# A change to a kernel

A Trainium2 kernel in Tile for eight cores. Each change is traced through the code before it is run; then its result is given, and at the end why.

## The inputs

From the reference program:

~~~python
kernel_name = 'mk_seq_postln_d1_jaxref_r8_811099'
~~~

The reference program's inputs, by name, type and shape, before any split over the cores:

~~~text
L0_attn_x: bfloat16 [8, 512, 128]
L0_attn_proj_mat: bfloat16 [8, 128]
L0_attn_Wq: bfloat16 [128, 128]
L0_attn_bq: bfloat16 [128]
L0_attn_Wk: bfloat16 [128, 128]
L0_attn_bk: bfloat16 [128]
L0_attn_Wv: bfloat16 [128, 128]
L0_attn_bv: bfloat16 [128]
L0_attn_Wo: bfloat16 [128, 128]
L0_attn_bo: bfloat16 [128]
L0_ffn_W1: bfloat16 [8, 128, 512]
L0_ffn_b1: bfloat16 [8, 512]
L0_ffn_W2: bfloat16 [8, 512, 128]
L0_ffn_b2: bfloat16 [8, 128]
L0_ffn_Wr: bfloat16 [128, 8]
L0_ffn_br: bfloat16 [8]
~~~

## The kernel

This version passes the check below.

~~~python
import contextlib
import math
import concourse.bass as bass
import concourse.tile as tile
from concourse import mybir
F32 = mybir.dt.float32
F16 = mybir.dt.float16
BF16 = mybir.dt.bfloat16
I16 = mybir.dt.int16
ALU = mybir.AluOpType
ACTF = mybir.ActivationFunctionType
ENG = mybir.EngineType
MAGIC = 12582912.0
TURN = 65536.0
P_SCALE = 4096.0
Q_SCALE = TURN / (2.0 * math.pi * math.sqrt(8.0)) / P_SCALE
EPS = 1e-5
def input_shard_spec():
    return {"L0_attn_x": (("core_a", "core_b", "hbm"), None, None)}
def kernel(tc, ins, outs):
    nc = tc.nc
    out = outs[0]
    I = {k.split("_", 1)[1]: v for k, v in ins.items()}
    groups = [list(range(8))]
    es = contextlib.ExitStack()
    with es:
        cp = es.enter_context(tc.sbuf_pool(name="const", bufs=1))
        fp = es.enter_context(tc.sbuf_pool(name="feat", bufs=3))
        wp = es.enter_context(tc.sbuf_pool(name="work", bufs=2))
        hp = es.enter_context(tc.sbuf_pool(name="hid", bufs=8))
        pf = es.enter_context(tc.psum_pool(name="pf", bufs=2))
        kpools = contextlib.ExitStack()
        pk = kpools.enter_context(tc.psum_pool(name="pk", bufs=2))
        psm = kpools.enter_context(tc.psum_pool(name="pks", bufs=1))
        x_sb = cp.tile([128, 4, 128], BF16, name="x_sb")
        nc.sync.dma_start(out=x_sb[:], in_=I["attn_x"][0].rearrange("(p t) d -> p t d", t=4))
        w_sb = cp.tile([128, 4, 128], BF16, name="w_sb")
        nc.scalar.dma_start(out=w_sb[:, 0, :], in_=I["attn_Wk"][:, :])
        prep = cp.tile([64, 128], BF16, name="prep")
        nc.sync.dma_start(out=prep[:], in_=I["attn_proj_mat"][:, :].unsqueeze(0).broadcast_to([8, 8, 128]))
        nc.scalar.preload_act_table_set("silu_and_others")
        ident = cp.tile([128, 128], BF16, name="ident")
        nc.gpsimd.memset(ident[:], 1.0)
        nc.gpsimd.affine_select(out=ident[:], in_=ident[:], pattern=[[-1, 128]], compare_op=ALU.is_equal, fill=0.0, base=0, channel_multiplier=1)
        rows = cp.tile([1, 4, 128], BF16, name="rows")
        nc.gpsimd.dma_start(out=rows[:, 0, :], in_=I["attn_bk"][:].unsqueeze(0))
        mask = cp.tile([64, 8], F32, name="mask")
        nc.gpsimd.memset(mask[:], P_SCALE)
        nc.gpsimd.affine_select(out=mask[:], in_=mask[:], pattern=[[-8, 8]], compare_op=ALU.is_ge, fill=0.0, base=0, channel_multiplier=1)
        nc.gpsimd.affine_select(out=mask[:], in_=mask[:], pattern=[[8, 8]], compare_op=ALU.is_ge, fill=0.0, base=7, channel_multiplier=-1)
        for i, n in ((2, "attn_bv"), (1, "attn_bq"), (3, "attn_bo")):
            nc.gpsimd.dma_start(out=rows[:, i, :], in_=I[n][:].unsqueeze(0))
        for i, n in ((1, "attn_Wv"), (2, "attn_Wq"), (3, "attn_Wo")):
            nc.sync.dma_start(out=w_sb[:, i, :], in_=I[n][:, :])
        w1 = cp.tile([128, 8, 512], BF16, name="w1")
        w1r = cp.tile([127, 8, 512], BF16, name="w1r")
        w2 = cp.tile([128, 8, 4, 128], BF16, name="w2")
        b2 = cp.tile([8, 128], BF16, name="b2")
        wr = cp.tile([128, 8], BF16, name="wr")
        wr16 = cp.tile([128, 8], F16, name="wr16")
        wrr = cp.tile([128, 8], BF16, name="wrr")
        nc.gpsimd.memset(wrr[:], 0.0)
        nc.sync.dma_start(out=wr[0:127], in_=I["ffn_Wr"][0:127, :])
        nc.sync.dma_start(out=wr[127:128], in_=I["ffn_br"][:].unsqueeze(0))
        nc.sync.dma_start(out=wrr[0:127], in_=I["ffn_Wr"][127:128, :].broadcast_to([127, 8]))
        nc.sync.dma_start(out=w1[0:127], in_=I["ffn_W1"][:, 0:127, :].rearrange("e d h -> d e h"))
        nc.sync.dma_start(out=w1r[:], in_=I["ffn_W1"][:, 127, :].unsqueeze(0).broadcast_to([127, 8, 512]))
        nc.sync.dma_start(out=w1[127:128], in_=I["ffn_b1"][:, :].unsqueeze(0))
        nc.sync.dma_start(out=w2[:], in_=I["ffn_W2"][:, :, :].rearrange("e (p c) d -> p e c d", c=4))
        nc.sync.dma_start(out=b2[:], in_=I["ffn_b2"][:, :])
        kT = cp.tile([65, 2, 512], F16, name="kT")
        qT = cp.tile([65, 2, 512], F16, name="qT")
        bdp = cp.tile([65, 8, 128], BF16, name="bdp")
        ones = cp.tile([1, 512], BF16, name="ones")
        nc.vector.memset(bdp[64:65], MAGIC)
        nc.vector.memset(ones[:], 1.0)
        nc.vector.memset(kT[64:65], 1.0)
        nc.gpsimd.memset(qT[64:65], 1.0)
        mhalf = cp.tile([128, 128], F16, name="mhalf")
        nc.gpsimd.memset(mhalf[:], -0.5)
        pw = cp.tile([128, 1], F32, name="pw")
        nc.gpsimd.memset(pw[:], -0.5)
        x1T = cp.tile([128, 4, 128], F16, name="x1T")
        nc.gpsimd.memset(x1T[:], 1.0)
        kvpad = cp.tile([128, 2, 4, 4, 32], F16, name="kvpad")
        nc.gpsimd.memset(kvpad[:].rearrange("p a b c d -> p (a b c d)"), 0.0)
        ident16 = cp.tile([128, 128], F16, name="ident16")
        nc.gpsimd.tensor_copy(out=ident16[:], in_=ident[:])
        xT = cp.tile([128, 4, 128], BF16, name="xT")
        wT = cp.tile([128, 4, 128], BF16, name="wT")
        xTf = xT[:].rearrange("p t q -> p (t q)")
        v_sb = cp.tile([128, 4, 128], F16, name="v_sb")
        m8 = cp.tile([128, 4, 8], F32, name="m8")
        sin_s = 2.0 * math.pi / TURN
        half_s = math.pi / TURN
        def sines(ps, n, s_out, u_out, sq):
            w = ps[:].bitcast(I16).rearrange("p (n two) -> p n two", two=2)[:, :, 0]
            hs = wp.tile([128, 1024], F16, name="hs", tag="hs", bufs=4)
            nc.scalar.activation(hs[:, 0:n], w, ACTF.Sin, scale=half_s)
            nc.scalar.activation(s_out, w, ACTF.Sin, scale=sin_s)
            sq.tensor_tensor(out=u_out, in0=hs[:, 0:n], in1=hs[:, 0:n], op=ALU.mult)
        def new_feat():
            return fp.tile([128, 2048], F16, name="fs", tag="fs"), fp.tile([128, 2048], F16, name="fu", tag="fu")
        def project(tgt, wi, ri, lo, hi, first, pool, tag):
            n = hi - lo
            for a in range(2):
                ps = pool.tile([64, 512], F32, name="pj", tag=tag)
                nc.tensor.matmul(ps[:, 0:n], wT[:, wi, 64 * a : 64 * a + 64], xTf[:, lo:hi], start=True, stop=False)
                nc.tensor.matmul(ps[:, 0:n], rows[:, ri, 64 * a : 64 * a + 64], ones[:, 0:n], start=False, stop=True)
                if first and a == 0:
                    nc.scalar.activation(tgt[0:64, a, lo:hi], ps[:, 0:n], ACTF.Copy, scale=Q_SCALE)
                else:
                    nc.vector.tensor_scalar(out=tgt[0:64, a, lo:hi], in0=ps[:, 0:n], scalar1=Q_SCALE, scalar2=None, op0=ALU.mult)
        with tc.manual_schedule(engines={ENG.PE, ENG.Activation}):
            pt = psm.tile([128, 4, 128], BF16, name="pt", tag="misc")
            for t in range(4):
                nc.tensor.transpose(pt[:, t, :], x_sb[:, t, :], ident[:])
            pt2 = psm.tile([128, 4, 128], BF16, name="pt2", tag="kv")
            nc.tensor.transpose(pt2[:, 0, :], w_sb[:, 0, :], ident[:])
            nc.vector.tensor_copy(out=xT[:, 0:1, :], in_=pt[:, 0:1, :])
            nc.scalar.copy(out=wT[:, 0, :], in_=pt2[:, 0, :])
            for j in range(8):
                if j % 3 != 2:
                    nc.vector.tensor_scalar(out=bdp[0:64, j, :], in0=prep[:], scalar1=mask[:, j : j + 1], scalar2=None, op0=ALU.mult)
                else:
                    nc.scalar.activation(bdp[0:64, j, :], prep[:], ACTF.Copy, scale=mask[:, j : j + 1])
            project(kT, 0, 0, 0, 128, True, pk, "kf")
            nc.vector.tensor_copy(out=xT[:, 1:4, :], in_=pt[:, 1:4, :])
            KF = [new_feat() for _ in range(3)]
            KF.append(None)
            def kmm(ps, t, a, hh):
                nc.tensor.matmul(ps, kT[:, a, 128 * t : 128 * t + 128], bdp[:, 4 * hh : 4 * hh + 4, :], start=True, stop=True)
            def kunit(u):
                ps = pk.tile([128, 1024], F32, name="ps", tag="kf")
                for hh in range(2):
                    kmm(ps[:, 512 * hh : 512 * hh + 512], u // 2, u % 2, hh)
                return ps
            def ksines(u, ps):
                if u // 2 == 3 and u % 2 == 0:
                    KF[3] = new_feat()
                sl = slice(1024 * (u % 2), 1024 * (u % 2) + 1024)
                sines(ps, 1024, KF[u // 2][0][:, sl], KF[u // 2][1][:, sl], nc.vector)
            u0 = []
            for hh in range(2):
                ps = pf.tile([128, 512], F32, name="psf", tag="f")
                kmm(ps[:], 0, 0, hh)
                u0.append(ps)
            KP = {1: kunit(1)}
            for hh in range(2):
                sl = slice(512 * hh, 512 * hh + 512)
                sines(u0[hh], 512, KF[0][0][:, sl], KF[0][1][:, sl], nc.vector)
            for i in (1, 2, 3):
                nc.tensor.transpose(pt2[:, i, :], w_sb[:, i, :], ident[:])
            nc.vector.tensor_copy(out=wT[:, 1:4, :], in_=pt2[:, 1:4, :])
            project(kT, 0, 0, 128, 512, False, pf, "f")
            KP[2] = kunit(2)
            ksines(1, KP[1])
            pv = psm.tile([128, 4, 128], F32, name="pv", tag="misc")
            for t in range(4):
                nc.tensor.matmul(pv[:, t, :], xT[:, t, :], wT[:, 1, :], start=True, stop=False, skip_group_check=True)
                nc.tensor.matmul(pv[:, t, :], ones[:, 0:128], rows[:, 2, :], start=False, stop=True, skip_group_check=True)
            nc.vector.tensor_copy(out=v_sb[:], in_=pv[:])
            kv = psm.tile([128, 2, 128], F32, name="kv", tag="kv")
            warm = psm.tile([128, 512], F32, name="warm", tag="misc")
            def kvmm(u):
                t, a = u // 2, u % 2
                if a == 0:
                    nc.tensor.matmul(kv[:, 0, :], mhalf[:], v_sb[:, t, :], start=(t == 0), stop=False, skip_group_check=True)
                for h in range(8 * a, 8 * a + 8):
                    for c, f in ((0, KF[t][1]), (1, KF[t][0])):
                        nc.tensor.matmul(kv[:, c, 8 * h : 8 * h + 8], f[:, 128 * h : 128 * h + 128], v_sb[:, t, 8 * h : 8 * h + 8],
                                         start=False, stop=(u == 7 or u == 6), skip_group_check=True)
            def qmm(t, q):
                ps = pf.tile([128, 512], F32, name="psf", tag="f")
                for j in range(4):
                    nc.tensor.matmul(ps[:, 128 * j : 128 * j + 128], bdp[:, 4 * (q % 2) + j, :], qT[:, q // 2, 128 * t : 128 * t + 128], start=True, stop=True)
                return ps
            F = [None] * 4
            P = {}
            for u in range(8):
                if u >= 1 and u + 2 < 8:
                    KP[u + 2] = kunit(u + 2)
                if u >= 1 and u + 1 < 8:
                    ksines(u + 1, KP[u + 1])
                if u == 2:
                    project(qT, 2, 1, 0, 512, False, pf, "f")
                if u == 6:
                    for q in range(2):
                        P[0, q] = qmm(0, q)
                if u >= 3:
                    for k in range(3):
                        nc.tensor.matmul(warm[:], mhalf[:], KF[u // 2][0][:, 1024 * (u % 2) : 1024 * (u % 2) + 512], start=True, stop=True)
                kvmm(u)
        nc.vector.tensor_tensor(out=wr16[:], in0=wr[:], in1=wrr[:], op=ALU.subtract)
        for e in range(0, 8, 2):
            nc.vector.tensor_tensor(out=w1[0:127, e : e + 2], in0=w1[0:127, e : e + 2], in1=w1r[:, e : e + 2], op=ALU.subtract)
        kvc = cp.tile([128, 128], F16, name="kvc")
        for c, sc in ((0, 4.0 / 128), (1, 1.0 / 128)):
            dst = bass.AP(tensor=kvpad[:].tensor, offset=kvpad[:, c, 0, 0, 0:8].offset, ap=[kvpad[:].ap[0], [128, 4], [40, 4], [1, 8]])
            nc.vector.tensor_scalar(out=dst, in0=kv[:, c, :].rearrange("p (g j d) -> p g j d", g=4, j=4), scalar1=sc, scalar2=None, op0=ALU.mult)
        nc.vector.tensor_scalar(out=kvc[:], in0=kv[:, 0, :], scalar1=4.0 / 128, scalar2=None, op0=ALU.mult)
        kpools.close()
        pz_pool = es.enter_context(tc.psum_pool(name="pz", bufs=2))
        pe_pool = es.enter_context(tc.psum_pool(name="pe", bufs=2))
        psa = es.enter_context(tc.psum_pool(name="psa", bufs=1))
        def qsines(t, q):
            sl = slice(512 * q, 512 * q + 512)
            sines(P[t, q], 512, F[t][0][:, sl], F[t][1][:, sl], nc.vector if t < 2 else nc.gpsimd)
        def ln_stats(src):
            st = wp.tile([128, 6], F32, name="st")
            mv = wp.tile([128, 2], F32, name="mv")
            rs = wp.tile([128, 1], F32, name="rs")
            nc.vector.bn_stats(out=st[:], in_=src)
            nc.vector.bn_aggr(out=mv[:], in_=st[:])
            nc.gpsimd.tensor_scalar(out=rs[:], in0=mv[:, 1:2], scalar1=EPS, scalar2=None, op0=ALU.add)
            nc.gpsimd.tensor_tensor(out=rs[:], in0=rs[:], in1=pw[:], op=ALU.pow)
            return mv, rs
        def ln_apply(dst, src, mv, rs):
            nc.vector.tensor_scalar(out=dst, in0=src, scalar1=mv[:, 0:1], scalar2=rs[:], op0=ALU.subtract, op1=ALU.mult)
        X1, R, RT = {}, {}, {}
        def attend(t):
            fs, fu = F[t]
            po = psa.tile([128, 128], F32, name="po", tag="att")
            for j in range(4):
                for c, f in ((0, fu), (1, fs)):
                    for g in range(4):
                        h = 4 * g + j
                        nc.tensor.matmul(po[32 * g : 32 * g + 32, :], kvpad[:, c, g, j, :], f[:, 128 * h : 128 * h + 128],
                                         start=(j == 0 and c == 0), stop=False, skip_group_check=True)
            for g in range(4):
                nc.tensor.matmul(po[32 * g : 32 * g + 32, :], kvc[:, 32 * g : 32 * g + 32], mhalf[:], start=False, stop=True, skip_group_check=True)
            yield
            oT = wp.tile([128, 128], F16, name="oT")
            nc.vector.tensor_copy(out=oT[:], in_=po[:])
            py = psa.tile([128, 128], F32, name="py", tag="att")
            nc.tensor.matmul(py[:], xT[:, t, :], ident[:], start=True, stop=False)
            nc.tensor.matmul(py[:], ones[:, 0:128], rows[:, 3, :], start=False, stop=False)
            nc.tensor.matmul(py[:], oT[:], wT[:, 3, :], start=False, stop=True)
            yield
            mv, rs = ln_stats(py[:])
            yield
            yield
            x1 = wp.tile([128, 128], F16, name="x1", bufs=3)
            X1[t] = x1
            ln_apply(x1[:], py[:], mv, rs)
            pT = psa.tile([128, 128], F16, name="pT", tag="att")
            nc.tensor.transpose(pT[:], x1[:], ident16[:])
            yield
            nc.vector.tensor_copy(out=x1T[0:127, t, :], in_=pT[0:127, :])
            pl = psa.tile([128, 8], F32, name="pl", tag="att")
            nc.tensor.matmul(pl[:], x1T[:, t, :], wr16[:], start=True, stop=True)
            yield
            lg = wp.tile([128, 8], F32, name="lg")
            nc.vector.tensor_copy(out=lg[:], in_=pl[:])
            nc.vector.max(out=m8[:, t, :], in_=lg[:])
            nb = wp.tile([128, 1], F32, name="nb")
            nc.vector.tensor_scalar(out=nb[:], in0=m8[:, t, 0:1], scalar1=m8[:, t, 1:2], scalar2=-0.5, op0=ALU.add, op1=ALU.mult)
            th = wp.tile([128, 8], F32, name="th")
            nc.scalar.activation(th[:], lg[:], ACTF.Tanh, bias=nb[:])
            mk = wp.tile([128, 8], F32, name="mk")
            nc.vector.tensor_scalar(out=mk[:], in0=lg[:], scalar1=m8[:, t, 1:2], scalar2=0.5, op0=ALU.is_ge, op1=ALU.mult)
            yield
            r = wp.tile([128, 8], F16, name="r")
            R[t] = r
            nc.vector.scalar_tensor_tensor(out=r[:], in0=th[:], scalar=1.0, in1=mk[:], op0=ALU.add, op1=ALU.mult)
            prT = psa.tile([8, 128], F16, name="prT", tag="att")
            nc.tensor.transpose(prT[:], r[:], ident16[:])
            yield
            rT = wp.tile([8, 128], F16, name="rT")
            RT[t] = rT
            nc.vector.tensor_copy(out=rT[:], in_=prT[:])
            yield
        PZ, HT, PE_, SC = {}, {}, {}, {}
        def w1mm(t, e):
            pz = pz_pool.tile([128, 512], F32, name="pz", tag="pz")
            for c in range(4):
                lw = w1[:, e, :].rearrange("p (h c) -> p c h", c=4)[:, c, :]
                nc.tensor.matmul(pz[:, 128 * c : 128 * c + 128], lw, x1T[:, t, :], start=True, stop=True)
            PZ[t, e] = pz
        def relu(t, e):
            ht = hp.tile([128, 4, 128], BF16, name="ht", tag="ht")
            if e % 2 == 0 and not (t > 1 and e == 4):
                nc.vector.tensor_scalar(out=ht[:].rearrange("p a b -> p (a b)"), in0=PZ[t, e][:], scalar1=0.0, scalar2=None, op0=ALU.max)
            else:
                nc.scalar.activation(ht[:].rearrange("p a b -> p (a b)"), PZ[t, e][:], ACTF.Relu)
            HT[t, e] = ht
        def w2mm(t, e):
            if e % 4 == 0:
                PE_[t, e // 4] = pe_pool.tile([128, 4, 128], F32, name="pe", tag="pe")
            for c in range(4):
                nc.tensor.matmul(PE_[t, e // 4][:, e % 4, :], HT[t, e][:, c, :], w2[:, e, c, :], start=(c == 0), stop=(c == 3), skip_group_check=True)
        def weigh(t, half):
            sc = wp.tile([128, 4, 128], BF16, name="sc", tag="sc", bufs=3)
            nc.vector.tensor_tensor(out=sc[:], in0=PE_[t, half][:], in1=R[t][:, 4 * half : 4 * half + 4].unsqueeze(2).broadcast_to([128, 4, 128]), op=ALU.mult)
            SC[t, half] = sc
        def finish(t):
            weigh(t, 1)
            py = psa.tile([128, 128], F32, name="py2", tag="fin")
            nc.tensor.matmul(py[:], ident16[:], X1[t][:], start=True, stop=False)
            nc.tensor.matmul(py[:], RT[t][:], b2[:], start=False, stop=False)
            for e4 in range(4):
                nc.tensor.matmul(py[:], ident[:], SC[t, 0][:, e4, :], start=False, stop=False)
            yield
            for e4 in range(4):
                nc.tensor.matmul(py[:], ident[:], SC[t, 1][:, e4, :], start=False, stop=(e4 == 3))
            yield
            mv, rs = ln_stats(py[:])
            yield
            yield
            y = wp.tile([128, 128], BF16, name="y")
            ln_apply(y[:], py[:], mv, rs)
            every = cp.tile([128, 8, 128], BF16, name=f"every{t}")
            with tc.collective(replica_groups=groups, shared_outs=[every[:]], sems=1) as cc:
                (recv,) = cc.sems
                inc = cc.remote_dma_broadcast_einops(every[:], y[:], remote_sem=recv, repeat="R p f -> S p R f")
                cc.wait_inc(recv, inc, acquire=[every[:]])
            nc.sync.dma_start(out=out[:, :, :].rearrange("r (p t) d -> p t r d", t=4)[:, t], in_=every[:])
            yield
        def go(gen):
            if gen is not None:
                next(gen, None)
        def keep_warm(t, q):
            pw_ = psa.tile([128, 512], F32, name="warmq", tag="fin")
            for k in range(2):
                nc.tensor.matmul(pw_[:], mhalf[:], F[t][0][:, 512 * q : 512 * q + 512], start=True, stop=True)
        with tc.manual_schedule(engines={ENG.PE, ENG.Activation, ENG.DVE}):
            F[0] = new_feat()
            F[1] = new_feat()
            att = {0: attend(0)}
            for q in range(4):
                qsines(0, q)
                P[(0, q + 2) if q < 2 else (1, q - 2)] = qmm(0, q + 2) if q < 2 else qmm(1, q - 2)
                keep_warm(0, q)
            go(att[0])
            for q in range(4):
                go(att[0])
                qsines(1, q)
                if q < 2:
                    P[1, q + 2] = qmm(1, q + 2)
                elif q == 2:
                    F[2] = new_feat()
                    P[2, 0] = qmm(2, 0)
                if q < 2:
                    keep_warm(1, q)
            go(att[0])
            w1mm(0, 0)
            go(att[0])
            P[2, 1] = qmm(2, 1)
            qsines(2, 0)
            fin = None
            for t in range(4):
                if t < 3:
                    att[t + 1] = attend(t + 1)
                nxt = att.get(t + 1)
                f_next = t + 2 if t < 2 else None
                for i in range(8):
                    if i < 7:
                        w1mm(t, i + 1)
                    elif t < 3:
                        w1mm(t + 1, 0)
                    relu(t, i)
                    if i == 0 or (t == 0 and i == 1):
                        go(att[t])
                    if f_next and i in (0, 2, 4):
                        qsines(f_next, i // 2 + 1)
                    if f_next and i in (0, 2):
                        P[f_next, i // 2 + 2] = qmm(f_next, i // 2 + 2)
                    if t == 0 and i == 4:
                        F[3] = new_feat()
                        P[3, 0] = qmm(3, 0)
                    if t == 0 and i == 6:
                        qsines(3, 0)
                        P[3, 1] = qmm(3, 1)
                    if i > 0:
                        w2mm(t, i - 1)
                    elif t > 0:
                        w2mm(t - 1, 7)
                    if i in (1, 2, 3, 4, 5):
                        go(fin)
                    go(nxt)
                    if i == 5:
                        weigh(t, 0)
                fin = finish(t)
            w2mm(3, 7)
            for _ in range(5):
                go(fin)
~~~

## The check

Each version is built for the chip and then run in the instruction-level simulator with its race detector on. The run must end, and the outputs must be finite and agree with the reference within bounds. A version can fail by a data race, a semaphore race, a deadlock, NaN or inf, wrong values, a read of memory that it has not written, or a refusal by the build. The simulator fills memory that was never written with NaN and refuses most reads of bytes that still belong to an earlier tile. Tile gives a tile its slot at its first write; tiles of one tag take their slots in the order in which the code first writes them, while other ready work may be reordered; a deadlock over slots is found when the kernel is built.

## Change 1, to the kernel above

~~~diff
--- before.py
+++ after.py
@@ -15,6 +15,23 @@
 P_SCALE = 4096.0
 Q_SCALE = TURN / (2.0 * math.pi * math.sqrt(8.0)) / P_SCALE
 EPS = 1e-5
+ORDER = """
+sh00:A sh01:A sq00:D ss00:A sq01:G ss01:A ps02:P wm00:P sh02:A ps03:P wm01:P sh03:A sq02:D ss02:A sq03:D ss03:A ps12:P wm02:P
+sh12:A ps10:P po0:P sh10:A sq12:D wm03:P ss12:A sq10:D ss10:A oT0:D ps11:P py0:P wm12:P sh11:A bn0:D ps13:P ag0:D wm10:P ss11:A
+sq11:D ad0:G pw0:G sh13:A wm11:P ps23:P ss13:A lg0:D sq13:G m80:D x10:D sh23:A mk0:D ps21:P nb0:D pT0:P wm13:P th0:A sq23:D x1T0:A
+po1:P sh21:A r0:D ss23:A rB00:P sq21:D rB01:P ss21:A oT1:D ps22:P xr00:D py1:P prT0:P sh22:A ps32:P xr01:D w100:P rT0:A w102:P
+ss22:A sq22:G re00:D res0:P w105:P re02:A ps20:P bn1:D w200:P re05:A ag1:D w107:P ad1:G w101:P sh20:A pw1:G re07:D w205:P re01:A
+w104:P sq20:G w202:P lg1:D re04:D ss20:A w103:P w106:P sh32:A w207:P m81:D x11:D w201:P re03:A nb1:D po2:P sq32:G mk1:D re06:D
+th1:A ss32:A w203:P r1:D oT2:D w206:P w204:P py2:P pT1:P b20:D rB10:P bn2:D x1T1:A rB11:P a20:D ag2:D ps30:P xr10:D d20:G ad2:G
+ps31:P p20:G sh30:A prT1:P xr11:D w111:P pw2:G rT1:A w113:P ss30:A re11:D w116:P sq30:G re13:A ps33:P y0:D w112:P re16:A lg2:D
+w114:P m82:D x12:D res1:P sh33:A w213:P re14:D w216:P re12:A w115:P sq33:G mk2:D pT2:P nb2:D w214:P sh31:A re15:D w117:P x1T2:A
+w110:P th2:A re17:D w212:P sq31:G ss31:A w215:P w211:P re10:A r2:D rB20:P ss33:A rB21:P xr20:D w210:P w217:P po3:P xr21:D b21:D
+w123:P oT3:D w126:P a21:D re23:A w124:P d21:G re26:D py3:P p21:G prT2:P re24:A w125:P bn3:D rT2:A w120:P y1:D re25:A w121:P ag3:D
+re20:D res2:P ad3:G w224:P re21:A pw3:G w122:P w225:P re22:D w127:P w221:P re27:A w226:P lg3:D m83:D w223:P x13:D w220:P nb3:D
+mk3:D pT3:P w222:P th3:A x1T3:D w227:P r3:D rB31:P b22:D prT3:P rB30:P a22:D xr31:D rT3:A d22:G p22:G xr30:D w136:P w134:P re36:A
+y2:D w130:P re34:D res3:P re30:A w131:P w236:P re31:D w132:P w137:P re32:A w234:P re37:D w135:P w231:P re35:A w133:P w237:P re33:D
+w230:P w232:P w235:P w233:P b23:D a23:D d23:G p23:G y3:D
+"""
 def input_shard_spec():
     return {"L0_attn_x": (("core_a", "core_b", "hbm"), None, None)}
 def kernel(tc, ins, outs):
@@ -57,40 +74,43 @@
         w2 = cp.tile([128, 8, 4, 128], BF16, name="w2")
         b2 = cp.tile([8, 128], BF16, name="b2")
         wr = cp.tile([128, 8], BF16, name="wr")
-        wr16 = cp.tile([128, 8], F16, name="wr16")
-        wrr = cp.tile([128, 8], BF16, name="wrr")
-        nc.gpsimd.memset(wrr[:], 0.0)
-        nc.sync.dma_start(out=wr[0:127], in_=I["ffn_Wr"][0:127, :])
-        nc.sync.dma_start(out=wr[127:128], in_=I["ffn_br"][:].unsqueeze(0))
-        nc.sync.dma_start(out=wrr[0:127], in_=I["ffn_Wr"][127:128, :].broadcast_to([127, 8]))
+        nc.sync.dma_start(out=wr[:], in_=I["ffn_Wr"][:, :])
+        brb = cp.tile([128, 8], BF16, name="brb")
+        nc.sync.dma_start(out=brb[:], in_=I["ffn_br"][:].unsqueeze(0).broadcast_to([128, 8]))
+        bocol = cp.tile([128, 1], BF16, name="bocol")
+        nc.gpsimd.dma_start(out=bocol[:], in_=I["attn_bo"][:].unsqueeze(1), allow_slow_non_contiguous=True)
         nc.sync.dma_start(out=w1[0:127], in_=I["ffn_W1"][:, 0:127, :].rearrange("e d h -> d e h"))
         nc.sync.dma_start(out=w1r[:], in_=I["ffn_W1"][:, 127, :].unsqueeze(0).broadcast_to([127, 8, 512]))
         nc.sync.dma_start(out=w1[127:128], in_=I["ffn_b1"][:, :].unsqueeze(0))
         nc.sync.dma_start(out=w2[:], in_=I["ffn_W2"][:, :, :].rearrange("e (p c) d -> p e c d", c=4))
         nc.sync.dma_start(out=b2[:], in_=I["ffn_b2"][:, :])
-        kT = cp.tile([65, 2, 512], F16, name="kT")
-        qT = cp.tile([65, 2, 512], F16, name="qT")
-        bdp = cp.tile([65, 8, 128], BF16, name="bdp")
+        kT = cp.tile([128, 2, 512], F16, name="kT")
+        qT = cp.tile([128, 2, 512], F16, name="qT")
+        bdp = cp.tile([128, 8, 128], BF16, name="bdp")
         ones = cp.tile([1, 512], BF16, name="ones")
-        nc.vector.memset(bdp[64:65], MAGIC)
+        nc.vector.memset(bdp[64:128], MAGIC / 64)
         nc.vector.memset(ones[:], 1.0)
-        nc.vector.memset(kT[64:65], 1.0)
-        nc.gpsimd.memset(qT[64:65], 1.0)
+        nc.vector.memset(kT[64:128], 1.0)
+        nc.gpsimd.memset(qT[64:128], 1.0)
         mhalf = cp.tile([128, 128], F16, name="mhalf")
         nc.gpsimd.memset(mhalf[:], -0.5)
         pw = cp.tile([128, 1], F32, name="pw")
         nc.gpsimd.memset(pw[:], -0.5)
-        x1T = cp.tile([128, 4, 128], F16, name="x1T")
-        nc.gpsimd.memset(x1T[:], 1.0)
+        x1t = cp.tile([128, 4, 128], F16, name="x1t")
+        nc.gpsimd.memset(x1t[:], 1.0)
         kvpad = cp.tile([128, 2, 4, 4, 32], F16, name="kvpad")
         nc.gpsimd.memset(kvpad[:].rearrange("p a b c d -> p (a b c d)"), 0.0)
-        ident16 = cp.tile([128, 128], F16, name="ident16")
-        nc.gpsimd.tensor_copy(out=ident16[:], in_=ident[:])
+        cen = cp.tile([128, 128], BF16, name="cen")
+        nc.gpsimd.tensor_scalar(out=cen[:], in0=ident[:], scalar1=-1.0 / 128, scalar2=None, op0=ALU.add)
+        xin = cp.tile([128, 136], F16, name="xin")
+        nc.gpsimd.tensor_copy(out=xin[:, 0:128], in_=ident[:])
+        ident16 = xin[:, 0:128]
+        woT = cp.tile([128, 136], F16, name="woT")
+        bo16 = cp.tile([1, 136], F16, name="bo16")
         xT = cp.tile([128, 4, 128], BF16, name="xT")
         wT = cp.tile([128, 4, 128], BF16, name="wT")
         xTf = xT[:].rearrange("p t q -> p (t q)")
         v_sb = cp.tile([128, 4, 128], F16, name="v_sb")
-        m8 = cp.tile([128, 4, 8], F32, name="m8")
         sin_s = 2.0 * math.pi / TURN
         half_s = math.pi / TURN
         def sines(ps, n, s_out, u_out, sq):
@@ -151,7 +171,8 @@
                 sines(u0[hh], 512, KF[0][0][:, sl], KF[0][1][:, sl], nc.vector)
             for i in (1, 2, 3):
                 nc.tensor.transpose(pt2[:, i, :], w_sb[:, i, :], ident[:])
-            nc.vector.tensor_copy(out=wT[:, 1:4, :], in_=pt2[:, 1:4, :])
+            nc.vector.tensor_copy(out=wT[:, 1:3, :], in_=pt2[:, 1:3, :])
+            nc.vector.tensor_copy(out=woT[:, 0:128], in_=pt2[:, 3, :])
             project(kT, 0, 0, 128, 512, False, pf, "f")
             KP[2] = kunit(2)
             ksines(1, KP[1])
@@ -160,8 +181,12 @@
                 nc.tensor.matmul(pv[:, t, :], xT[:, t, :], wT[:, 1, :], start=True, stop=False, skip_group_check=True)
                 nc.tensor.matmul(pv[:, t, :], ones[:, 0:128], rows[:, 2, :], start=False, stop=True, skip_group_check=True)
             nc.vector.tensor_copy(out=v_sb[:], in_=pv[:])
+            pw3 = psm.tile([128, 24], F32, name="pw3", tag="misc")
+            nc.tensor.matmul(pw3[:, 0:8], cen[:], wr[:], start=True, stop=True)
+            nc.vector.tensor_copy(out=xin[:, 128:136], in_=pw3[:, 0:8])
+            pw4 = psm.tile([128, 24], F32, name="pw4", tag="misc")
+            nc.vector.tensor_copy(out=bo16[:, 0:128], in_=rows[:, 3, :])
             kv = psm.tile([128, 2, 128], F32, name="kv", tag="kv")
-            warm = psm.tile([128, 512], F32, name="warm", tag="misc")
             def kvmm(u):
                 t, a = u // 2, u % 2
                 if a == 0:
@@ -170,12 +195,16 @@
                     for c, f in ((0, KF[t][1]), (1, KF[t][0])):
                         nc.tensor.matmul(kv[:, c, 8 * h : 8 * h + 8], f[:, 128 * h : 128 * h + 128], v_sb[:, t, 8 * h : 8 * h + 8],
                                          start=False, stop=(u == 7 or u == 6), skip_group_check=True)
+            def router_fold():
+                nc.tensor.matmul(pw4[:, 0:8], w_sb[:, 3, :], xin[:, 128:136], start=True, stop=True)
+                nc.tensor.matmul(pw4[0:1, 8:16], bocol[:], xin[:, 128:136], start=True, stop=True)
+                nc.vector.tensor_copy(out=woT[:, 128:136], in_=pw4[:, 0:8])
+                nc.vector.tensor_copy(out=bo16[:, 128:136], in_=pw4[0:1, 8:16])
             def qmm(t, q):
                 ps = pf.tile([128, 512], F32, name="psf", tag="f")
                 for j in range(4):
                     nc.tensor.matmul(ps[:, 128 * j : 128 * j + 128], bdp[:, 4 * (q % 2) + j, :], qT[:, q // 2, 128 * t : 128 * t + 128], start=True, stop=True)
                 return ps
-            F = [None] * 4
             P = {}
             for u in range(8):
                 if u >= 1 and u + 2 < 8:
@@ -187,11 +216,12 @@
                 if u == 6:
                     for q in range(2):
                         P[0, q] = qmm(0, q)
+                if u == 2:
+                    router_fold()
+                    warm = psm.tile([128, 512], F32, name="warm", tag="misc")
                 if u >= 3:
-                    for k in range(3):
-                        nc.tensor.matmul(warm[:], mhalf[:], KF[u // 2][0][:, 1024 * (u % 2) : 1024 * (u % 2) + 512], start=True, stop=True)
+                    nc.tensor.matmul(warm[:], mhalf[:], KF[u // 2][0][:, 1024 * (u % 2) : 1024 * (u % 2) + 512], start=True, stop=True)
                 kvmm(u)
-        nc.vector.tensor_tensor(out=wr16[:], in0=wr[:], in1=wrr[:], op=ALU.subtract)
         for e in range(0, 8, 2):
             nc.vector.tensor_tensor(out=w1[0:127, e : e + 2], in0=w1[0:127, e : e + 2], in1=w1r[:, e : e + 2], op=ALU.subtract)
         kvc = cp.tile([128, 128], F16, name="kvc")
@@ -200,187 +230,183 @@
             nc.vector.tensor_scalar(out=dst, in0=kv[:, c, :].rearrange("p (g j d) -> p g j d", g=4, j=4), scalar1=sc, scalar2=None, op0=ALU.mult)
         nc.vector.tensor_scalar(out=kvc[:], in0=kv[:, 0, :], scalar1=4.0 / 128, scalar2=None, op0=ALU.mult)
         kpools.close()
-        pz_pool = es.enter_context(tc.psum_pool(name="pz", bufs=2))
-        pe_pool = es.enter_context(tc.psum_pool(name="pe", bufs=2))
-        psa = es.enter_context(tc.psum_pool(name="psa", bufs=1))
-        def qsines(t, q):
-            sl = slice(512 * q, 512 * q + 512)
-            sines(P[t, q], 512, F[t][0][:, sl], F[t][1][:, sl], nc.vector if t < 2 else nc.gpsimd)
-        def ln_stats(src):
-            st = wp.tile([128, 6], F32, name="st")
-            mv = wp.tile([128, 2], F32, name="mv")
-            rs = wp.tile([128, 1], F32, name="rs")
-            nc.vector.bn_stats(out=st[:], in_=src)
-            nc.vector.bn_aggr(out=mv[:], in_=st[:])
-            nc.gpsimd.tensor_scalar(out=rs[:], in0=mv[:, 1:2], scalar1=EPS, scalar2=None, op0=ALU.add)
-            nc.gpsimd.tensor_tensor(out=rs[:], in0=rs[:], in1=pw[:], op=ALU.pow)
-            return mv, rs
-        def ln_apply(dst, src, mv, rs):
-            nc.vector.tensor_scalar(out=dst, in0=src, scalar1=mv[:, 0:1], scalar2=rs[:], op0=ALU.subtract, op1=ALU.mult)
-        X1, R, RT = {}, {}, {}
-        def attend(t):
-            fs, fu = F[t]
-            po = psa.tile([128, 128], F32, name="po", tag="att")
+        pz_pool = es.enter_context(tc.psum_pool(name="pz", bufs=3))
+        patt = es.enter_context(tc.psum_pool(name="patt", bufs=2))
+        pacc = es.enter_context(tc.psum_pool(name="pacc", bufs=1))
+        T = {}
+        OPS = {}
+        def op(f):
+            OPS[f.__name__] = f
+            return f
+        def fkey(t):
+            if ("fs", t) not in T:
+                T["fs", t], T["fu", t] = new_feat()
+            return T["fs", t], T["fu", t]
+        def phase(t, q):
+            w = T["ps", t, q][:].bitcast(I16).rearrange("p (n two) -> p n two", two=2)[:, :, 0]
+            return w, slice(512 * q, 512 * q + 512)
+        @op
+        def ps(e, t, q):
+            T["ps", t, q] = qmm(t, q)
+        @op
+        def sh(e, t, q):
+            T["hs", t, q] = wp.tile([128, 512], F16, name="hs5", tag="hs5", bufs=5)
+            nc.scalar.activation(T["hs", t, q][:], phase(t, q)[0], ACTF.Sin, scale=half_s)
+        @op
+        def ss(e, t, q):
+            w, sl = phase(t, q)
+            nc.scalar.activation(fkey(t)[0][:, sl], w, ACTF.Sin, scale=sin_s)
+        @op
+        def sq(e, t, q):
+            e.tensor_tensor(out=fkey(t)[1][:, 512 * q : 512 * q + 512], in0=T["hs", t, q][:], in1=T["hs", t, q][:], op=ALU.mult)
+        @op
+        def wm(e, t, q):
+            pw_ = pz_pool.tile([128, 512], F32, name="warmq", tag="pz")
+            nc.tensor.matmul(pw_[:], mhalf[:], fkey(t)[0][:, 512 * q : 512 * q + 512], start=True, stop=True)
+        def copy(e, out, in_):
+            if e is nc.scalar:
+                e.copy(out=out, in_=in_)
+            else:
+                e.tensor_copy(out=out, in_=in_)
+        @op
+        def po(e, t):
+            fs, fu = fkey(t)
+            p = T["po", t] = patt.tile([128, 128], F32, name="po", tag="att")
             for j in range(4):
                 for c, f in ((0, fu), (1, fs)):
                     for g in range(4):
                         h = 4 * g + j
-                        nc.tensor.matmul(po[32 * g : 32 * g + 32, :], kvpad[:, c, g, j, :], f[:, 128 * h : 128 * h + 128],
+                        nc.tensor.matmul(p[32 * g : 32 * g + 32, :], kvpad[:, c, g, j, :], f[:, 128 * h : 128 * h + 128],
                                          start=(j == 0 and c == 0), stop=False, skip_group_check=True)
             for g in range(4):
-                nc.tensor.matmul(po[32 * g : 32 * g + 32, :], kvc[:, 32 * g : 32 * g + 32], mhalf[:], start=False, stop=True, skip_group_check=True)
-            yield
-            oT = wp.tile([128, 128], F16, name="oT")
-            nc.vector.tensor_copy(out=oT[:], in_=po[:])
-            py = psa.tile([128, 128], F32, name="py", tag="att")
-            nc.tensor.matmul(py[:], xT[:, t, :], ident[:], start=True, stop=False)
-            nc.tensor.matmul(py[:], ones[:, 0:128], rows[:, 3, :], start=False, stop=False)
-            nc.tensor.matmul(py[:], oT[:], wT[:, 3, :], start=False, stop=True)
-            yield
-            mv, rs = ln_stats(py[:])
-            yield
-            yield
-            x1 = wp.tile([128, 128], F16, name="x1", bufs=3)
-            X1[t] = x1
-            ln_apply(x1[:], py[:], mv, rs)
-            pT = psa.tile([128, 128], F16, name="pT", tag="att")
-            nc.tensor.transpose(pT[:], x1[:], ident16[:])
-            yield
-            nc.vector.tensor_copy(out=x1T[0:127, t, :], in_=pT[0:127, :])
-            pl = psa.tile([128, 8], F32, name="pl", tag="att")
-            nc.tensor.matmul(pl[:], x1T[:, t, :], wr16[:], start=True, stop=True)
-            yield
-            lg = wp.tile([128, 8], F32, name="lg")
-            nc.vector.tensor_copy(out=lg[:], in_=pl[:])
-            nc.vector.max(out=m8[:, t, :], in_=lg[:])
-            nb = wp.tile([128, 1], F32, name="nb")
-            nc.vector.tensor_scalar(out=nb[:], in0=m8[:, t, 0:1], scalar1=m8[:, t, 1:2], scalar2=-0.5, op0=ALU.add, op1=ALU.mult)
-            th = wp.tile([128, 8], F32, name="th")
-            nc.scalar.activation(th[:], lg[:], ACTF.Tanh, bias=nb[:])
-            mk = wp.tile([128, 8], F32, name="mk")
-            nc.vector.tensor_scalar(out=mk[:], in0=lg[:], scalar1=m8[:, t, 1:2], scalar2=0.5, op0=ALU.is_ge, op1=ALU.mult)
-            yield
-            r = wp.tile([128, 8], F16, name="r")
-            R[t] = r
-            nc.vector.scalar_tensor_tensor(out=r[:], in0=th[:], scalar=1.0, in1=mk[:], op0=ALU.add, op1=ALU.mult)
-            prT = psa.tile([8, 128], F16, name="prT", tag="att")
-            nc.tensor.transpose(prT[:], r[:], ident16[:])
-            yield
-            rT = wp.tile([8, 128], F16, name="rT")
-            RT[t] = rT
-            nc.vector.tensor_copy(out=rT[:], in_=prT[:])
-            yield
-        PZ, HT, PE_, SC = {}, {}, {}, {}
-        def w1mm(t, e):
-            pz = pz_pool.tile([128, 512], F32, name="pz", tag="pz")
+                nc.tensor.matmul(p[32 * g : 32 * g + 32, :], kvc[:, 32 * g : 32 * g + 32], mhalf[:], start=False, stop=True, skip_group_check=True)
+        @op
+        def oT(e, t):
+            T["oT", t] = wp.tile([128, 128], F16, name="oT")
+            copy(e, T["oT", t][:], T["po", t][:])
+        @op
+        def py(e, t):
+            p = T["py", t] = patt.tile([128, 136], F32, name="py", tag="att")
+            nc.tensor.matmul(p[:], xT[:, t, :], xin[:], start=True, stop=False)
+            nc.tensor.matmul(p[:], ones[:, 0:128], bo16[:], start=False, stop=False)
+            nc.tensor.matmul(p[:], T["oT", t][:], woT[:], start=False, stop=True)
+        def bn_(t, k, src):
+            T["st", t, k] = wp.tile([128, 6], F32, name="st")
+            nc.vector.bn_stats(out=T["st", t, k][:], in_=src)
+        def ag_(t, k):
+            T["mv", t, k] = wp.tile([128, 2], F32, name="mv", bufs=4)
+            nc.vector.bn_aggr(out=T["mv", t, k][:], in_=T["st", t, k][:])
+        def ad_(t, k):
+            T["rs", t, k] = wp.tile([128, 1], F32, name="rs", bufs=4)
+            nc.gpsimd.tensor_scalar(out=T["rs", t, k][:], in0=T["mv", t, k][:, 1:2], scalar1=EPS, scalar2=None, op0=ALU.add)
+        def pw_(t, k):
+            nc.gpsimd.tensor_tensor(out=T["rs", t, k][:], in0=T["rs", t, k][:], in1=pw[:], op=ALU.pow)
+        def norm(t, k, dst, src):
+            nc.vector.tensor_scalar(out=dst, in0=src, scalar1=T["mv", t, k][:, 0:1], scalar2=T["rs", t, k][:], op0=ALU.subtract, op1=ALU.mult)
+        OPS["bn"] = lambda e, t: bn_(t, 0, T["py", t][:, 0:128])
+        OPS["ag"] = lambda e, t: ag_(t, 0)
+        OPS["ad"] = lambda e, t: ad_(t, 0)
+        OPS["pw"] = lambda e, t: pw_(t, 0)
+        OPS["b2"] = lambda e, t: bn_(t, 1, T["acc", t][:])
+        OPS["a2"] = lambda e, t: ag_(t, 1)
+        OPS["d2"] = lambda e, t: ad_(t, 1)
+        OPS["p2"] = lambda e, t: pw_(t, 1)
+        @op
+        def lg(e, t):
+            T["lg", t] = wp.tile([128, 8], F32, name="lg")
+            nc.vector.scalar_tensor_tensor(out=T["lg", t][:], in0=T["py", t][:, 128:136], scalar=T["rs", t, 0][:], in1=brb[:], op0=ALU.mult, op1=ALU.add)
+        @op
+        def x1(e, t):
+            T["x1", t] = wp.tile([128, 128], F16, name="x1", bufs=3)
+            norm(t, 0, T["x1", t][:], T["py", t][:, 0:128])
+        @op
+        def pT(e, t):
+            T["pT", t] = patt.tile([128, 128], F16, name="pT", tag="att")
+            nc.tensor.transpose(T["pT", t][:], T["x1", t][:], ident16)
+        @op
+        def x1T(e, t):
+            copy(e, x1t[0:127, t, :], T["pT", t][0:127, :])
+        @op
+        def m8(e, t):
+            T["m8", t] = wp.tile([128, 8], F32, name="m8")
+            nc.vector.max(out=T["m8", t][:], in_=T["lg", t][:])
+        @op
+        def nb(e, t):
+            T["nb", t] = wp.tile([128, 1], F32, name="nb")
+            m = T["m8", t]
+            nc.vector.tensor_scalar(out=T["nb", t][:], in0=m[:, 0:1], scalar1=m[:, 1:2], scalar2=-0.5, op0=ALU.add, op1=ALU.mult)
+        @op
+        def mk(e, t):
+            T["mk", t] = wp.tile([128, 8], F32, name="mk")
+            nc.vector.tensor_scalar(out=T["mk", t][:], in0=T["lg", t][:], scalar1=T["m8", t][:, 1:2], scalar2=0.5, op0=ALU.is_ge, op1=ALU.mult)
+        @op
+        def th(e, t):
+            T["th", t] = wp.tile([128, 8], F32, name="th")
+            nc.scalar.activation(T["th", t][:], T["lg", t][:], ACTF.Tanh, bias=T["nb", t][:])
+        @op
+        def r(e, t):
+            T["r", t] = wp.tile([128, 8], F16, name="r")
+            nc.vector.scalar_tensor_tensor(out=T["r", t][:], in0=T["th", t][:], scalar=1.0, in1=T["mk", t][:], op0=ALU.add, op1=ALU.mult)
+        @op
+        def rB(e, t, h):
+            p = T["rB", t, h] = pz_pool.tile([128, 4, 128], F32, name="rB", tag="pz")
+            for k in range(4):
+                i = 4 * h + k
+                nc.tensor.matmul(p[:, k, :], T["r", t][:, i : i + 1].broadcast_to([128, 128]), ident16, start=True, stop=True)
+        @op
+        def xr(e, t, h):
+            if ("xr", t) not in T:
+                T["xr", t] = wp.tile([128, 8, 128], F16, name="xr")
+            nc.vector.tensor_tensor(out=T["xr", t][:, 4 * h : 4 * h + 4, :], in0=T["rB", t, h][:],
+                                    in1=x1t[:, t, :].unsqueeze(1).broadcast_to([128, 4, 128]), op=ALU.mult)
+        @op
+        def prT(e, t):
+            T["prT", t] = patt.tile([8, 128], F16, name="prT", tag="att")
+            nc.tensor.transpose(T["prT", t][:], T["r", t][:], ident16)
+        @op
+        def rT(e, t):
+            T["rT", t] = wp.tile([8, 128], F16, name="rT")
+            copy(e, T["rT", t][:], T["prT", t][:])
+        @op
+        def res(e, t):
+            T["acc", t] = pacc.tile([128, 128], F32, name="acc", tag="acc")
+            T["left", t] = 8
+            nc.tensor.matmul(T["acc", t][:], ident16, T["x1", t][:], start=True, stop=False, skip_group_check=True)
+            nc.tensor.matmul(T["acc", t][:], T["rT", t][:], b2[:], start=False, stop=False, skip_group_check=True)
+        @op
+        def w1_(e, t, i):
+            p = T["pz", t, i] = pz_pool.tile([128, 512], F32, name="pz", tag="pz")
             for c in range(4):
-                lw = w1[:, e, :].rearrange("p (h c) -> p c h", c=4)[:, c, :]
-                nc.tensor.matmul(pz[:, 128 * c : 128 * c + 128], lw, x1T[:, t, :], start=True, stop=True)
-            PZ[t, e] = pz
-        def relu(t, e):
-            ht = hp.tile([128, 4, 128], BF16, name="ht", tag="ht")
-            if e % 2 == 0 and not (t > 1 and e == 4):
-                nc.vector.tensor_scalar(out=ht[:].rearrange("p a b -> p (a b)"), in0=PZ[t, e][:], scalar1=0.0, scalar2=None, op0=ALU.max)
+                lw = w1[:, i, :].rearrange("p (h c) -> p c h", c=4)[:, c, :]
+                nc.tensor.matmul(p[:, 128 * c : 128 * c + 128], lw, T["xr", t][:, i, :], start=True, stop=True)
+        @op
+        def re(e, t, i):
+            ht = T["ht", t, i] = hp.tile([128, 512], BF16, name="ht", tag="ht")
+            if e is nc.scalar:
+                e.activation(ht[:], T["pz", t, i][:], ACTF.Relu)
             else:
-                nc.scalar.activation(ht[:].rearrange("p a b -> p (a b)"), PZ[t, e][:], ACTF.Relu)
-            HT[t, e] = ht
-        def w2mm(t, e):
-            if e % 4 == 0:
-                PE_[t, e // 4] = pe_pool.tile([128, 4, 128], F32, name="pe", tag="pe")
+                e.tensor_scalar(out=ht[:], in0=T["pz", t, i][:], scalar1=0.0, scalar2=None, op0=ALU.max)
+        @op
+        def w2_(e, t, i):
+            T["left", t] -= 1
             for c in range(4):
-                nc.tensor.matmul(PE_[t, e // 4][:, e % 4, :], HT[t, e][:, c, :], w2[:, e, c, :], start=(c == 0), stop=(c == 3), skip_group_check=True)
-        def weigh(t, half):
-            sc = wp.tile([128, 4, 128], BF16, name="sc", tag="sc", bufs=3)
-            nc.vector.tensor_tensor(out=sc[:], in0=PE_[t, half][:], in1=R[t][:, 4 * half : 4 * half + 4].unsqueeze(2).broadcast_to([128, 4, 128]), op=ALU.mult)
-            SC[t, half] = sc
-        def finish(t):
-            weigh(t, 1)
-            py = psa.tile([128, 128], F32, name="py2", tag="fin")
-            nc.tensor.matmul(py[:], ident16[:], X1[t][:], start=True, stop=False)
-            nc.tensor.matmul(py[:], RT[t][:], b2[:], start=False, stop=False)
-            for e4 in range(4):
-                nc.tensor.matmul(py[:], ident[:], SC[t, 0][:, e4, :], start=False, stop=False)
-            yield
-            for e4 in range(4):
-                nc.tensor.matmul(py[:], ident[:], SC[t, 1][:, e4, :], start=False, stop=(e4 == 3))
-            yield
-            mv, rs = ln_stats(py[:])
-            yield
-            yield
-            y = wp.tile([128, 128], BF16, name="y")
-            ln_apply(y[:], py[:], mv, rs)
+                nc.tensor.matmul(T["acc", t][:], T["ht", t, i][:, 128 * c : 128 * c + 128], w2[:, i, c, :], start=False,
+                                 stop=(c == 3 and T["left", t] == 0), skip_group_check=True)
+        OPS["w1"], OPS["w2"] = OPS["w1_"], OPS["w2_"]
+        @op
+        def y(e, t):
+            yt = wp.tile([128, 128], BF16, name="y")
+            norm(t, 1, yt[:], T["acc", t][:])
             every = cp.tile([128, 8, 128], BF16, name=f"every{t}")
             with tc.collective(replica_groups=groups, shared_outs=[every[:]], sems=1) as cc:
                 (recv,) = cc.sems
-                inc = cc.remote_dma_broadcast_einops(every[:], y[:], remote_sem=recv, repeat="R p f -> S p R f")
+                inc = cc.remote_dma_broadcast_einops(every[:], yt[:], remote_sem=recv, repeat="R p f -> S p R f")
                 cc.wait_inc(recv, inc, acquire=[every[:]])
             nc.sync.dma_start(out=out[:, :, :].rearrange("r (p t) d -> p t r d", t=4)[:, t], in_=every[:])
-            yield
-        def go(gen):
-            if gen is not None:
-                next(gen, None)
-        def keep_warm(t, q):
-            pw_ = psa.tile([128, 512], F32, name="warmq", tag="fin")
-            for k in range(2):
-                nc.tensor.matmul(pw_[:], mhalf[:], F[t][0][:, 512 * q : 512 * q + 512], start=True, stop=True)
+        T["ps", 0, 0], T["ps", 0, 1] = P[0, 0], P[0, 1]
+        engine = {"P": nc.tensor, "A": nc.scalar, "D": nc.vector, "G": nc.gpsimd}
         with tc.manual_schedule(engines={ENG.PE, ENG.Activation, ENG.DVE}):
-            F[0] = new_feat()
-            F[1] = new_feat()
-            att = {0: attend(0)}
-            for q in range(4):
-                qsines(0, q)
-                P[(0, q + 2) if q < 2 else (1, q - 2)] = qmm(0, q + 2) if q < 2 else qmm(1, q - 2)
-                keep_warm(0, q)
-            go(att[0])
-            for q in range(4):
-                go(att[0])
-                qsines(1, q)
-                if q < 2:
-                    P[1, q + 2] = qmm(1, q + 2)
-                elif q == 2:
-                    F[2] = new_feat()
-                    P[2, 0] = qmm(2, 0)
-                if q < 2:
-                    keep_warm(1, q)
-            go(att[0])
-            w1mm(0, 0)
-            go(att[0])
-            P[2, 1] = qmm(2, 1)
-            qsines(2, 0)
-            fin = None
-            for t in range(4):
-                if t < 3:
-                    att[t + 1] = attend(t + 1)
-                nxt = att.get(t + 1)
-                f_next = t + 2 if t < 2 else None
-                for i in range(8):
-                    if i < 7:
-                        w1mm(t, i + 1)
-                    elif t < 3:
-                        w1mm(t + 1, 0)
-                    relu(t, i)
-                    if i == 0 or (t == 0 and i == 1):
-                        go(att[t])
-                    if f_next and i in (0, 2, 4):
-                        qsines(f_next, i // 2 + 1)
-                    if f_next and i in (0, 2):
-                        P[f_next, i // 2 + 2] = qmm(f_next, i // 2 + 2)
-                    if t == 0 and i == 4:
-                        F[3] = new_feat()
-                        P[3, 0] = qmm(3, 0)
-                    if t == 0 and i == 6:
-                        qsines(3, 0)
-                        P[3, 1] = qmm(3, 1)
-                    if i > 0:
-                        w2mm(t, i - 1)
-                    elif t > 0:
-                        w2mm(t - 1, 7)
-                    if i in (1, 2, 3, 4, 5):
-                        go(fin)
-                    go(nxt)
-                    if i == 5:
-                        weigh(t, 0)
-                fin = finish(t)
-            w2mm(3, 7)
-            for _ in range(5):
-                go(fin)
+            for word in ORDER.split():
+                name, e = word.split(":")
+                base = next(k for k in sorted(OPS, key=len, reverse=True) if name.startswith(k) and name[len(k) :].isdigit())
+                OPS[base](engine[e], *[int(c) for c in name[len(base) :]])
~~~

### Trace

1. The diff in order.
 - `ORDER` is a new string that drives phase two.
 - `wr` loads whole. `wr16` and `wrr` go; `brb` [128,8] and `bocol` [128,1] come.
 - `kT`, `qT`, `bdp` grow to 128 partitions, with memsets on 64:128.
 - `x1T` is renamed `x1t`. `cen`, `xin`, `woT`, `bo16` are new, and `ident16` becomes `xin[:, 0:128]`.
 - `wT[:, 1:4]` splits into `wT[:, 1:3]` and `woT[:, 0:128]`.
 - `pw3` and `pw4` join tag "misc", and `warm` moves to u == 2.
 - The generators become `OPS`. PSUM is re-cut as pz 3, patt 2, pacc 1 beside pf 2.

2. PSUM space. Phase one has pf 2, pk 2 tiles of 4 KiB (4 banks) and psm 2 tags, so 8. After `kpools.close()` it is 2+3+2+1 = 8. The new [128,136] F32 output is 544 bytes, inside a bank.

3. Magic constant. `nc.vector.memset(bdp[64:128], MAGIC / 64)` stores 196608 = 1.5·2^17, exact in BF16. Against 64 rows of 1.0 it sums to 12582912. Does spreading it lose the phase? The sum still ends between 2^23 and 2^24, where fp32 has spacing 1. Intermediate roundings are at most about that size, a few parts in 65536 of a turn. Rows 0:64 come from `project` and the mask products; 64:128 from memsets. Nothing is unwritten.

4. Router algebra. `cen` is ident − 1/128; 0.9921875 and −0.0078125 are exact in BF16, and `cen` is symmetric, so `pw3` holds wr minus its column mean. For the post-attention row z, LN(z)·wr equals rs·(z·cwr). `py` columns 128:136 sum x·cwr, bo·cwr and o·(Wo folded). The fold uses `w_sb[:, 3, :]` untransposed as stationary, giving the sum over outputs of Wo[out,in]·cwr[out], the layout of `woT`. `lg` then multiplies by rs and adds `brb`. This agrees with the old logits to rounding.

5. Tag "misc", one slot. First writes run pt, pv, pw3, pw4, warm. pv is read by `v_sb`, pw3 by `xin[:, 128:136]`, both before pw4's matmuls at u == 2. warm is first written at u == 3, after both pw4 copies. Does the second `start=True` at `pw4[0:1, 8:16]` damage columns 0:8? By the Trainium skill's PSUM page, `first_mm` clears bits over the bank and not data, and nothing accumulates there afterwards. No cycle arises, since no reader waits on a later tile.

6. Name parsing. Keys are tried longest first and the remainder must be digits. "x1T0" takes x1T, "x10" takes x1, "res0" takes res, "re00" takes re, "w100" takes w1 with (0,0), "p20" takes p2, "b20" takes b2. Does `def ps` or `def r` overwrite a tile in use? `qmm` and `kunit` have local `ps`; the tiles `pw`, `w1`, `w2`, `b2` keep their names because those ops are lambdas or `w1_`, `w2_`.

7. Tag "f", two slots. The order is 00 01 02 03 12 10 11 13 23 21 22 32 20 30 31 33. First trip: ps02 needs ss00, which precedes it. Middle: ps22 follows ss23, ps32 follows ss21, ps20 follows ss22. Last: ps30 follows ss32, ps31 follows ss20, ps33 follows ss30. Tag hs5, five slots: sh10 needs sq00, sh32 needs sq13, sh31 needs sq22; each is earlier.

8. Tag "pz", three slots shared by wm, rB and pz. The wm tiles have no reader and free after their own matmul. rB00 and rB01 are freed by xr00 and xr01 before w100, w102, w105. w107 follows re00. For t=1, w111, w113, w116 fill three slots and w112 follows re11. For t=3, w136, w134, w130, with w131 after re36 and re34. No trip needs a fourth slot.

9. Tag "att", two slots. po0 and py0; pT0 takes po0's slot after oT0; po1 takes py0's after lg0 and x10; py1 takes pT0's after x1T0; prT0 takes po1's after oT1; po2 follows rT0. py2 and pT1 follow x11, lg1 and oT2. prT1 follows x1T1, and pT2 follows rT1. po3 then py3, and prT2 after oT3. All releases precede on the lists.

10. `acc`, one slot. res1 follows y0, res2 follows y1, res3 follows y2. Each res precedes its eight w2 items, so `T["left"]` exists and reaches 0 on the last. All 32 w2 indices occur, and b2x follows the eighth. Only `res` has `start=True`, so partial sums survive.

11. Features and hidden tiles. Tag fs, three slots: KF[3] takes KF[0]'s, then fs0, fs1, fs2 take KF[1], KF[2], KF[3], and fs3 takes fs0's. Its first write, ss32, comes after po0 and wm03. fu3 is first written by sq32 on GpSimd, also after po0. po1, po2 and po3 each follow their four sq and ss. Tag ht, eight slots: all eight w20x precede re11, and the same holds for later t. xr, two slots: xr20 needs xr0's readers, finished long before.

12. Expert weighting moved before W1. `rB` uses r as a step-0 stationary, so out[m,n] = r[n]. xr = r·x1t, with row 127 equal to r from the memset 1.0, so the b1 row of `w1` is scaled as well. Is r ever negative? r = (tanh+1)·mk with mk 0 or 0.5, so no, and relu(r·z) = r·relu(z). `x1T` precedes `xr` for each t (x1T3 on VectorE precedes xr31).

13. Operand legality. GpSimd touches only SBUF: `cen`, the `xin` copy, sq, ad, pw. `xr` and `lg` have one PSUM tensor input each. ScalarE copies write SBUF. BF16 with F16 matmuls match kT with bdp. `bocol` is 2-byte runs, slow but with an explicit flag; the Trainium skill's DMA page gives only a cost for that.

14. Cross-engine order. Does any D item wait on an A item that waits on a later D item? th0 needs nb0, earlier; r0 needs th0, earlier; lg waits pw on GpSimd, which needs ag, earlier. The list is topologically sorted throughout. Plain Tile dependencies cover the data edges.

15. Weighing. No fault was found. The riskiest new access is the shared three-slot "pz" rotation, closed by xr00 and xr01 preceding w100 and each re preceding the third-next w1. The remaining doubt is a builder check on the flagged DMA or on the step-0 stationary, or a top-2 flip from rounding. The forecast is a pass.

Verdict before the run: it passes the check (chance of passing: 83 in 100).

### Result

The version passed the check.

## Why change 1 passed

A near version read memory that it had not written, or went out of bounds:

~~~text
concourse.bass_interp.WorkerFailure: Worker process crashed during simulation: 3 (exit code 1), 6 (exit code 1), 8 (exit code 1)
Worker 3 raised RuntimeError: Attempt to read data for sbuf tensor xr_1289 (id: 165) accessed memory that's potentially conflicting with
- xr_1078 (line 359, id: 134)
(The other workers' errors are in this exception's `raised`, and on stderr.)
~~~

From that version to this one:

~~~diff
--- before.py
+++ after.py
@@ -356,5 +356,5 @@
         @op
         def xr(e, t, h):
-            if h == 0 or ("xr", t) not in T:
+            if ("xr", t) not in T:
                 T["xr", t] = wp.tile([128, 8, 128], F16, name="xr")
             nc.vector.tensor_tensor(out=T["xr", t][:, 4 * h : 4 * h + 4, :], in0=T["rB", t, h][:],
~~~

One place that breaks easily is the tile shared by the two `xr` halves. `ORDER` runs half 0 first for t = 0, 1 and 2, but t = 3 has `rB31` before `rB30` and `xr31` before `xr30`. `if ("xr", t) not in T:` takes one tile at whichever half comes first, so `xr31` fills indices 4 to 7, `xr30` fills 0 to 3 of the same tile, and all eight `w1` items for t = 3 come after both.

The near version tested `h == 0 or ("xr", t) not in T`. For t = 0 to 2 that allocates once, as here. For t = 3, `xr30` would rebind `T["xr", 3]` to a second tile holding only indices 0 to 3. `w136`, first on the list after it, reads index 6, and `w134` reads index 4, both unwritten there. Tag `xr` has two slots, so the fifth tile would likely reuse the slot of the third, which is that of t = 2. That fits the message, in which a read of `xr_1289` meets bytes of `xr_1078`; it names no reading instruction, so `w136` is likely rather than shown. The deciding rule is the check's refusal of a read of bytes that still belong to an earlier tile, with the tile choice coming from the code. On a chip such a read would return stale expert inputs (not run).

The trace in hindsight. The forecast was right. The passing verdict rests on the slot and order checks of steps 7 to 12, but none tests the place where the near version failed. Step 11 counts "xr, two slots" and step 12 mentions `xr31`; neither asks which tile `xr30` writes when it comes second at t = 3. Step 15 names the "pz" rotation as riskiest instead.

The result settles step 15's doubts in this run: the build accepted the flagged DMA and the step-0 stationary, and rounding kept the outputs within bounds.

To carry over. When a hand-written order replaces loops, check every lazily allocated tile that several ops fill in parts: find the trip whose parts run in the other order, and see that all parts and readers share one tile.
